# A model block: GELU FFNs, WKV mixing, mixture of experts, ALiBi attention

A Trainium2 kernel in raw Bass, and a series of changes to it. Each change is traced through the code, then its result is given.

The kernel takes 2 × 1024 tokens of width 256 through feed-forward, WKV, mixture-of-experts and causal attention layers, in groups of `GW` = 512 tokens. Each engine runs its own program inside one `nc.Block()`, and only semaphore counts order the engines against one another. The scalar engine's queue loads `x`, the sync engine loads weights and attention operands, the tensor engine multiplies float16 high and low parts into PSUM banks, and the scalar, vector and GPSIMD engines do activations, normalisation and copies. Attention runs in `NQ` = 8 units of four heads: while the tensor engine computes scores for unit `u`, it interleaves the 32 row-maximum blocks of unit `u + 1`, which the vector engine reduces from `mid`. Operand buffers alternate between two parities, so the next unit is loaded while the current one is consumed.

## The inputs

The reference program's inputs, by name, type and shape:

~~~text
L0_attn_x: float32 [2, 1024, 256]
L0_attn_W_key: float32 [64, 256]
L0_attn_W_value: float32 [64, 256]
L0_attn_W_output: float32 [256, 64]
L0_attn_W_shift: float32 [256, 256]
L0_attn_gate: float32 [256]
L0_attn_time_decay: float32 [64]
L0_attn_time_first: float32 [64]
L0_attn_ln_gamma: float32 [256]
L0_attn_ln_beta: float32 [256]
L0_ffn_W0: float32 [1024, 256]
L0_ffn_bias0: float32 [1024]
L0_ffn_W1: float32 [256, 1024]
L0_ffn_bias1: float32 [256]
L1_attn_Wq: float32 [256, 256]
L1_attn_bq: float32 [256]
L1_attn_Wk: float32 [256, 256]
L1_attn_bk: float32 [256]
L1_attn_Wv: float32 [256, 256]
L1_attn_bv: float32 [256]
L1_attn_Wo: float32 [256, 256]
L1_attn_bo: float32 [256]
L1_ffn_gate_w: float32 [8, 256]
L1_ffn_expert_fc1: float32 [8, 176, 256]
L1_ffn_expert_fc2: float32 [8, 176, 256]
L1_ffn_expert_proj: float32 [8, 256, 176]
L1_ffn_shared_fc1: float32 [704, 256]
L1_ffn_shared_fc2: float32 [704, 256]
L1_ffn_shared_proj: float32 [256, 704]
L1_ffn_shared_gate_w: float32 [1, 256]
~~~

## The kernel

This version passes the check below. Parts that the changes do not touch are left out, as marked.

~~~python
from contextlib import ExitStack
import math
import numpy as np
import concourse.bass as bass
from concourse import mybir
F32, F16 = mybir.dt.float32, mybir.dt.float16
ALU, ACT, AX = mybir.AluOpType, mybir.ActivationFunctionType, mybir.AxisListType
P = 128
B, T, D = 2, 1024, 256
KD = D // P
GT = 4
GW = GT * P
NG = B * T // GW
FF = 1024
FC = FF // P
NST = 64
NE, FE, FS = 8, 176, 704
FM = NE * FE + FS
MC = -(-FM // P)
ML = FM - (MC - 1) * P
NR = NE + 1
H = 16
DH = D // H
TT = T // P
HH = H // 2
QH = 4
NQ = B * H // QH
VW = DH + 1
KR = 4 + 3 * DH
KM = 96
QC = T // 512
MU = QH * TT
SS = 16.0
MASK = -60000.0
EPS = 1e-5
WS = 2.0 ** 8
US = 2.0 ** 4
CS = 2.0 ** 8
SEL = US / (WS * CS)
O_W0 = 0
O_W1 = O_W0 + KD * FF
O_SH = O_W1 + FC * D
O_WK = O_SH + KD * D
O_WV = O_WK + KD * NST
O_WO = O_WV + KD * NST
O_RT = O_WO + D
O_F1 = O_RT + 32
O_F2 = O_F1 + KD * FM
O_PR = O_F2 + KD * FM
O_AQ = O_PR + MC * D
O_AK = O_AQ + KD * D
O_AV = O_AK + KD * D
O_AO = O_AV + KD * D
WCOLS = O_AO + KD * D
WCH = 1000
RING = 4
SHARED = 49 * 1024
NCHUNK = WCOLS // WCH
NWG = NCHUNK // RING
assert WCOLS % WCH == 0 and NCHUNK % RING == 0
S_B0, S_LW, S_U, S_BQ, S_BK = 0, FC, FC + 1, FC + 2, FC + 4
SCOLS = FC + 6
R_B1, R_G, R_GAM, R_BET, R_BV, R_BO = range(6)
def block_kernel(nc, x_in, w_in, small_in, rows_in, ident_in, sel_in, order_in, masks_in, alibi_in, out):
    ctx = ExitStack()
    with ctx:
        def sb(name, shape, dt):
            return ctx.enter_context(nc.sbuf_tensor(name, shape, dt))
        def sem(name):
            return ctx.enter_context(nc.semaphore(name))
# ... lines 71 to 129 left out
        R = wkv_part("R", [P, 2, GT, D], F32)
# ... lines 131 to 139 left out
        zrstd = sb("zrstd", [P, GT], F32)
        kb = wkv_part("kb", [NST, GW], F32)
        wkv = wkv_part("wkv", [NST, GW], F32)
        decay = sb("decay", [NST, 1], F32)
        decayw = wkv_part("decayw", [NST, GW], F32)
        nu = sb("nu", [NST, 1], F32)
        st32 = wkv_part("st32", [NST, 2, GW], F32)
        sth = wkv_part("sth", [NST, 2, GW], F16)
        stl = wkv_part("stl", [NST, 2, GW], F16)
        def by_chunk(v):
            return v.rearrange("p (q j c) -> p q j c", q=QC, j=QH)
        qop = [by_chunk(att_part("qop", [P, QC * QH * 512], F16)), by_chunk(xTh[:].rearrange("p k c -> p (k c)"))]
        kop = [by_chunk(att_part("kop", [P, QC * QH * 512], F16)), by_chunk(xTl[:].rearrange("p k c -> p (k c)"))]
        vals = att_part("vals", [P, B * 2 * TT * HH * VW], F32)
        vals_by = vals.rearrange("p (m t h c) -> p m t h c", m=B * 2, t=TT, h=HH)
        prob_t = att_part("prob_t", [P, 2, QH * 512], F32).rearrange("p a (j c) -> p a j c", j=QH)
        rest = prob_t.rearrange("p a j c -> p (a j c)")
        p32 = rest[:, 0:2 * GW].rearrange("p (a c) -> p a c", a=2)
        psplit = rest[:, 2 * GW:4 * GW].bitcast(F16).rearrange("p (a h c) -> p a h c", a=2, h=2)
        att = stage_raw[:].rearrange("p (t d) -> p t d", d=QH * DH)
        o32 = t16[:].rearrange("p a b -> p (a b)").bitcast(F32)
        mxs = sb("mxs", [P, MU], F32)
        mneg = sb("mneg", [P, QC, MU // QC], F16)
        vq = hT[:, 1:1 + 2 * TT * QH * VW * 2 // GW + 1, :].rearrange("p a b -> p (a b)").bitcast(F32)[
            :, 0:2 * TT * QH * VW].rearrange("p (a t r) -> p a t r", a=2, t=TT)
        mT = hT[0:MU // QC, 0, :].rearrange("p (a h c) -> p a h c", a=2, h=QC)
        masks = sb("masks", [P, 2, P], F16)
        rec = sb("rec", [P, GT, QH], F32)
        bq4 = sb("bq4", [P, KD], F32)
        low_banks = [ctx.enter_context(nc.psum_tensor(f"bank{i}", [P, 512], F32)) for i in range(2)]
        mid = ctx.enter_context(nc.psum_tensor("mid", [P, 4, 512], F32))
        bank = [low_banks[0][:], low_banks[1][:]] + [mid[:, i, :] for i in range(4)]
        ybank = ctx.enter_context(nc.psum_tensor("ybank", [P, 2, 512], F32))
        tp = bank[0].bitcast(F16).rearrange("p (k c) -> p k c", k=KD)
        order4 = order[:].unsqueeze(1).to_broadcast([P, GT, NE])
        tp2 = bank[1].bitcast(F16).rearrange("p (k c) -> p k c", k=KD)
        x_in_done = sem("x_in_done")
        const_done = sem("const_done")
        w_in_done = [sem(f"w_in_done{i}") for i in range(RING)]
        w_high = sem("w_high")
        w_low = sem("w_low")
        set_done = sem("set_done")
        pool_set = sem("pool_set")
        x_done = sem("x_done")
        stat_done = sem("stat_done")
        aggr_done = sem("aggr_done")
        wait_carrier = sem("wait_carrier")
# ... lines 187 to 241 left out
        bq_done = sem("bq_done")
        qk_ready = sem("qk_ready")
        p32_done = sem("p32_done")
        ph_done = sem("ph_done")
        pl_done = sem("pl_done")
        v_ready = sem("v_ready")
        v_done = sem("v_done")
        scratch_done = [sem(f"scratch_done{i}") for i in range(2)]
        pos_done = sem("pos_done")
        fill_done = sem("fill_done")
        vones_done = sem("vones_done")
        vq_done = sem("vq_done")
        op_in = [sem(f"op_in{i}") for i in range(2)]
        ql_in = [sem(f"ql_in{i}") for i in range(2)]
        m_in = [[sem(f"m_in{i}{h}") for h in range(QC)] for i in range(2)]
        s_ready = sem("s_ready")
        mx_done = sem("mx_done")
        mneg_done = sem("mneg_done")
        mt_ready = sem("mt_ready")
# ... lines 261 to 275 left out
        op_dram = nc.dram_tensor("scratch_operands", [2, B * 2, KR * HH, T], F16).ap()
        RT_STEPS = 16
        def tokens(g, t=0, n=GW):
            return bass.ds(g * GW + t * P, n)
        def tiles(g, t=0, n=GT):
            return bass.ds(g * GT + t, n)
        def W(parts, col, n, rows_=P):
            return parts[0:rows_, col:col + n]
        def row(i, n):
            return rows[:, i:i + 1, :].to_broadcast([P, n, D])
        def pe_transpose_high(pe, n):
            pe.wait_ge(nh_done, n + 1)
            for t in range(GT):
                for k in range(KD):
                    last = nc.tensor.transpose(tp[:, k, t * P:(t + 1) * P], nh[:, t, k * P:(k + 1) * P], ident[:])
            last.then_inc(th_ready, 1)
        def pe_transpose_low(pe, n, ns):
            pe.wait_ge(nl_done, ns + 1)
            pe.wait_ge(xTh_done, n + 1)
            for t in range(GT):
                for k in range(KD):
                    last = nc.tensor.transpose(tp[:, k, t * P:(t + 1) * P], nl[:, t, k * P:(k + 1) * P], ident[:])
            last.then_inc(tl_ready, 1)
        def pe_router(pe, ns, g):
            pe.wait_ge(xTl_done, ns + 1)
            for t in range(GT):
                for i, (xs, ws) in enumerate(((xTh, wh), (xTh, wl), (xTl, wh))):
                    for k in range(KD):
                        last = nc.tensor.matmul(bank[0][:, t * NR:(t + 1) * NR], xs[:, k, tokens(g, t, P)],
                                                W(ws, O_RT + k * NR, NR), start=(i == 0 and k == 0),
                                                stop=(i == 2 and k == KD - 1))
            last.then_inc(rt_ready, 1)
        def pe_transpose_routes(pe, m):
            pe.wait_ge(ch_done, m + 1)
            for t in range(GT):
                last = nc.tensor.transpose(tp[0:2 * NR, 0, t * P:(t + 1) * P], ch[:, t, :], ident[:])
            last.then_inc(ct_ready, 1)
        def pe_ffn(pe, n, f, g, steps):
            pe.wait_ge(xTh_done, n + 1)
            def hidden(c):
                for k in range(KD):
                    for i, ws in enumerate((wh, wl)):
                        last = nc.tensor.matmul(bank[2 + c % 4], W(ws, O_W0 + k * FF + c * P, P),
                                                xTh[:, k, tokens(g)], start=(k == 0 and i == 0),
                                                stop=(k == KD - 1 and i == 1))
                last.then_inc(h_ready, 1)
            def project(c):
                pe.wait_ge(gelu_done, FC * f + c + 1)
                if c == 0:
                    pe.wait_ge(x_done, n + 1)
                    pe.wait_ge(w_low, 5)
                for t in range(GT):
                    for i, ws in enumerate((wh, wl)):
                        last = nc.tensor.matmul(ybank[:, t // 2, (t % 2) * D:(t % 2 + 1) * D],
                                                hT[:, c, t * P:(t + 1) * P], W(ws, O_W1 + c * D, D),
                                                start=(c == 0 and i == 0 and t % 2 == 0),
                                                stop=(c == FC - 1 and i == 1), skip_group_check=True)
                if c == FC - 1:
                    last.then_inc(y_ready, 1)
            for c in range(FC):
                hidden(c)
                if c >= 2:
                    project(c - 2)
                for step in steps.get(c, ()):
                    step(pe)
            project(FC - 2)
            project(FC - 1)
        def pe_moe(pe, n, ns, m, g, steps):
            def hidden(c):
# ... lines 345 to 355 left out
                nc.tensor.matmul(bank[1][0:rows_, :], sel[:, c * P:c * P + rows_], cT[:],
                                 start=True, stop=True).then_inc(C_ready, 1)
            def project(c):
                rows_ = P if c < MC - 1 else ML
# ... lines 360 to 426 left out
        def act_round(act, n):
            act.wait_ge(n32_done, n + 1)
            if not isinstance(n, int) or n:
                act.wait_ge(th_ready, n)
            nc.scalar.copy(nh[:], n32[:]).then_inc(nh_done, 1)
        def act_high_out(act, n, g):
            act.wait_ge(th_ready, n + 1)
            nc.scalar.copy(xTh[:, :, tokens(g)], tp).then_inc(xTh_done, 1)
        def act_exp_routes(act, m):
            act.wait_ge(dl_done, m + 1)
            nc.scalar.activation(er[:], dl[:], ACT.Exp).then_inc(er_done, 1)
        def act_routes_out(act, m):
            act.wait_ge(ct_ready, m + 1)
            nc.scalar.copy(cT[:], tp[0:2 * NR, 0, :]).then_inc(cT_done, 1)
        def act_weights(act, r):
            for j in range(RING):
                act.wait_ge(w_in_done[j], 16 * (r + 1))
                nc.scalar.activation(wh[:, bass.ds((RING * r + j) * WCH, WCH)], stage[:, j, :], ACT.Copy,
                                     scale=WS).then_inc(w_high, 1)
# ... lines 446 to 462 left out
        def act_wkv(act, q):
# ... lines 464 to 472 left out
            for j in range(2):
# ... lines 474 to 478 left out
                nc.scalar.copy(sth[:, j, :], st32[:, j, :]).then_inc(sth_done, 1)
        def dve_normalise(dve, n, g, first=False):
            dve_moments(dve, n, g, first)
            dve_scale(dve, n, g)
        def dve_moments(dve, n, g, first=False):
            dve.wait_ge(x_done, 1 if first else n - 2)
            for t in range(GT):
# ... lines 486 to 502 left out
        def dve_low(dve, n, ns):
            dve.wait_ge(nh_done, n + 1)
            if not isinstance(ns, int) or ns:
                dve.wait_ge(tl_ready, ns)
            nc.vector.tensor_tensor(nl[:], n32[:], nh[:], ALU.subtract).then_inc(nl_done, 1)
        def dve_low_out(dve, ns, g):
            dve.wait_ge(tl_ready, ns + 1)
            nc.vector.tensor_copy(xTl[:, :, tokens(g)], tp).then_inc(xTl_done, 1)
        def dve_skip(dve, n, j):
            dve.wait_ge(n32_done, n + 1)
            nc.vector.tensor_tensor(R[:, j, :, :], n32[:], omg[:].unsqueeze(1).to_broadcast([P, GT, D]),
                                    ALU.mult).then_inc(R_done, 1)
        def dve_routes(dve, m):
            at = [0]
            def step(ins):
                at[0] += 1
                ins.then_inc(rt_step, 1)
                dve.wait_ge(rt_step, RT_STEPS * m + at[0])
            def wide(v, n=NE):
                return v.unsqueeze(2).to_broadcast([P, GT, n])
# ... lines 523 to 595 left out
        def dve_wkv(dve, n, q, b):
# ... lines 597 to 650 left out
            for j in range(2):
                dve_sum(dve, n + j, 2 * b + j, 1 / WS)
        def pool_root(pool, n, src, dst, src_done, dst_done):
            pool.wait_ge(src_done, n + 1)
            nc.gpsimd.tensor_tensor(dst[:], src[:], mhalf[:], ALU.pow).then_inc(dst_done, 1)
        def pool_moe(pool, m, steps):
            for c in range(MC):
                rows_ = P if c < MC - 1 else ML
                pool.wait_ge(uh_done, MC * m + c + 1)
                nc.gpsimd.tensor_tensor(ul[0:rows_, c % 2, :], u32[0:rows_, c % 2, :], uh[0:rows_, c % 2, :],
                                        ALU.subtract).then_inc(ul_done, 1)
                for step in steps.get(c, ()):
                    step(pool)
        STEPS = [(qc, kt) for qc in reversed(range(QC)) for kt in range(4 * (qc + 1))]
        NS = len(STEPS)
        HEAVY = MU // QC
        M_SLOTS = {}
        for v in range(MU):
            slot = 2 + 28 * v // HEAVY if v < HEAVY else 31 + 17 * (v - HEAVY) // HEAVY
            M_SLOTS.setdefault(slot, []).append(v)
        M_OUT = sum(len(vs) for slot, vs in M_SLOTS.items() if slot < QH * (4 * QC + 2))
        HALF = 4 * QC
        def span(s):
            qc, kt = STEPS[s]
            return max(0, kt * P - qc * 512)
        def pe_qkv(pe, n, ns, a, g):
            pe.wait_ge(xTh_done, n + 1)
            pe.wait_ge(xTl_done, ns + 1)
            for i, off in enumerate((O_AQ, O_AK)):
                for m in range(KD):
# ... lines 681 to 683 left out
                    for k in range(KD):
                        for j, (ws, xs) in enumerate(((wh, xTh), (wh, xTl), (wl, xTh))):
                            last = nc.tensor.matmul(bank[2 + o % 2], W(ws, off + k * D + m * P, P),
                                                    xs[:, k, tokens(g)], start=(k == 0 and j == 0),
                                                    stop=(k == KD - 1 and j == 2))
# ... lines 689 to 691 left out
            for t in range(GT):
                for j, (xs, ws) in enumerate(((xTh, wh), (xTh, wl), (xTl, wh))):
                    for k in range(KD):
                        last = nc.tensor.matmul(ybank[:, t // 2, (t % 2) * D:(t % 2 + 1) * D], xs[:, k, tokens(g, t, P)],
                                                W(ws, O_AV + k * D, D), start=(j == 0 and k == 0),
                                                stop=(j == 2 and k == KD - 1))
# ... lines 698 to 724 left out
        PLACES = (((0, 2), (1,)), ((0, 1), (2,)))
        def sp_qkv(sp, a, b, j):
            for o in range(4):
                for part, done in ((0, ph_done), (1, pl_done)):
                    sp.wait_ge(done, 4 * a + o + 1 + 2 * part)
                    for place in PLACES[o // 2][part]:
                        row0 = (4 + place * DH) * HH
                        dst = op_dram[o // 2, bass.ds(2 * b + o % 2, 1), row0:row0 + P, j * GW:(j + 1) * GW]
                        sp.dma_start(dst.rearrange("m r n -> r (m n)"),
                                     psplit[:, o % 2, part, :]).then_inc(scratch_done[o % 2], 16)
        def sp_load(sp, i, par, c, q, done):
            op = (qop, kop)[c]
            src = op_dram[c, bass.ds(i, 1), :, q * 512:(q + 1) * 512].rearrange("m (r h) n -> r (m h) n", h=HH)
            sp.dma_start(op[par][0:KR, q, :, :], src[:, par * QH:(par + 1) * QH, :]).then_inc(done, 16)
        def sp_load_upper(sp, i, par):
            sp_load(sp, i, par, 1, 1, op_in[par])
            sp_load(sp, i, par, 0, 1, op_in[par])
        def sp_load_lower(sp, i, par):
            sp_load(sp, i, par, 1, 0, op_in[par])
            sp_load(sp, i, par, 0, 0, ql_in[par])
        def block_of(v):
            return v % HEAVY // GT, GT * (QC - 1 - v // HEAVY) + v % GT
        def pe_max_block(pe, u, par, v):
            j, qt = block_of(v)
            pe.wait_ge(mx_done, MU * u + v + 1)
            dst = mid[:, 2 * (v % 2):2 * (v % 2) + 2, :]
            n = (qt + 1) * P
            for q in range(-(-n // 512)):
                w = min(512, n - q * 512)
                nc.tensor.matmul(dst[:, q, 0:w], qop[par][0:KM, qt // GT, j, (qt % GT) * P:(qt % GT + 1) * P],
                                 kop[par][0:KM, q, j, 0:w], start=True, stop=False, skip_group_check=True)
            nc.tensor.matmul(dst[:, qt // 4, (qt % 4) * P:(qt % 4 + 1) * P], ident[:], masks[:, 0, :],
                             start=False, stop=True, skip_group_check=True).then_inc(s_ready, 1)
        def dve_max_block(dve, u, v):
            qt = block_of(v)[1]
            dve.wait_ge(s_ready, MU * u + v + 1)
            flat = mid[:, 2 * (v % 2):2 * (v % 2) + 2, :].rearrange("p a b -> p (a b)")
            nc.vector.tensor_reduce(mxs[:, v:v + 1], flat[:, 0:(qt + 1) * P], AX.X, ALU.max).then_inc(mx_done, 1)
        def dve_max_end(dve, u, h):
            dve.wait_ge(mx_done, MU * u + (h + 1) * HEAVY + 2)
            if not isinstance(u, int) or u:
                dve.wait_ge(mt_ready, 2 * u - 1 + h)
            nc.vector.tensor_scalar(mneg[:, h, :], mxs[:, h * HEAVY:(h + 1) * HEAVY], -1.0, None,
                                    ALU.mult).then_inc(mneg_done, 1)
        def pe_max_end(pe, u, h):
            pe.wait_ge(mneg_done, 2 * u + h + 1)
            if h:
                pe.wait_ge(att_done, 2 * u + 1)
                pe.wait_ge(mT_done, 2 * u + 1)
            elif not isinstance(u, int) or u:
                pe.wait_ge(mT_done, 2 * u)
            nc.tensor.transpose(ybank[0:HEAVY, 1, 0:P // 2].bitcast(F16), mneg[:, h, :], ident[:]).then_inc(mt_ready, 1)
        def act_max_end(act, u, par, h):
            act.wait_ge(mt_ready, 2 * u + h + 1)
            nc.scalar.copy(mT[:, par, h, :], ybank[0:HEAVY, 1, 0:P // 2].bitcast(F16)).then_inc(mT_done, 1)
        def sp_max_row(sp, u, par, h):
            sp.wait_ge(mT_done, 2 * u + h + 1)
            sp.dma_start(qop[par][KM:KM + 1, QC - 1 - h, :, :].rearrange("p j c -> p (j c)"),
                         mT[:, par, h, :]).then_inc(m_in[par][h], 16)
        def pe_scores(pe, u, par, s, j):
            qc, kt = STEPS[s]
            c0 = span(s)
            e = QH * s + j
            pe.wait_ge(exp_done, QH * NS * u + e + 1)
            diag = kt >= 4 * qc
            last = nc.tensor.matmul(bank[e % 2][:, c0:512],
                                    kop[par][0:KM + 1, kt // GT, j, (kt % GT) * P:(kt % GT + 1) * P],
                                    qop[par][0:KM + 1, qc, j, c0:512], start=True, stop=not diag,
                                    skip_group_check=True)
            if diag:
                last = nc.tensor.matmul(bank[e % 2][:, c0:c0 + P], ident[:], masks[:, 1, :], start=False, stop=True,
                                        skip_group_check=True)
            last.then_inc(st_ready, 1)
        def act_exp(act, u, s):
            c0 = span(s)
            act.wait_ge(pv_done, NS * u + s + 1)
            for j in range(QH):
                e = QH * s + j
                act.wait_ge(st_ready, QH * NS * u + e + 1)
                nc.scalar.activation(prob_t[:, s % 2, j, c0:512], bank[e % 2][:, c0:512], ACT.Exp,
                                     scale=1 / SS).then_inc(exp_done, 1)
        def pe_values(pe, u, par, s):
            qc, kt = STEPS[s]
            c0 = span(s)
            pe.wait_ge(exp_done, QH * NS * u + QH * (s + 1) + 2)
            for j in range(QH):
                last = nc.tensor.matmul(ybank[32 * j:32 * j + VW, 0, c0:512],
                                        vq[:, par, kt, j * VW:(j + 1) * VW],
                                        prob_t[:, s % 2, j, c0:512], start=(kt == 0), stop=(kt == 4 * qc + 3),
                                        skip_group_check=True)
            last.then_inc(pv_done, 1)
        def act_out(act, u, i):
            act.wait_ge(pv_done, NS * u + (HALF, NS)[i] + 2)
            nc.scalar.copy(o32, ybank[:, 0, :]).then_inc(o32_done, 1)
# ... lines 819 to 823 left out
        def dve_out(dve, u, i):
            dve.wait_ge(ot_ready, 2 * u + i + 1)
            ot = ybank[:, 1, :].rearrange("p (t j c) -> p t j c", t=GT, j=QH)
            nc.vector.reciprocal(rec[:], ot[:, :, :, DH]).then_inc(rec_done, 1)
            dve.wait_ge(rec_done, 2 * u + i + 1)
            dst = att[:, bass.ds(u * TT + (QC - 1 - i) * GT, GT), :].rearrange("p t (j c) -> p t j c", j=QH)
            nc.vector.tensor_tensor(dst, ot[:, :, :, 0:DH], rec[:].unsqueeze(3).to_broadcast([P, GT, QH, DH]),
                                    ALU.mult).then_inc(att_done, 1)
        def pe_unit(pe, u, par, i, nxt=True):
            pe.wait_ge(vq_done, u + 1)
            pe.wait_ge(m_in[par][0], 16 * (i + 1))
            for s in range(NS):
                if s == HALF:
                    pe.wait_ge(m_in[par][1], 16 * (i + 1))
                for j in range(QH):
                    pe_scores(pe, u, par, s, j)
                    for v in M_SLOTS.get(QH * s + j, ()) if nxt else ():
                        if v == 0:
                            pe.wait_ge(op_in[1 - par], 48 * (i + par + 1))
                        if v == HEAVY:
                            pe.wait_ge(ql_in[1 - par], 16 * (i + par + 1))
                        pe_max_block(pe, u + 1, 1 - par, v)
                if s == 1:
                    pe_max_end(pe, u, 1)
                if s == HALF and nxt:
                    pe_max_end(pe, u + 1, 0)
                if s == HALF + 1:
                    pe.wait_ge(mT_done, 2 * u + (3 if nxt else 2))
                    pe_out(pe, u, 0)
                if s >= 1:
                    pe_values(pe, u, par, s - 1)
            pe_values(pe, u, par, NS - 1)
            pe.wait_ge(att_done, 2 * u + 2)
            pe_out(pe, u, 1)
        def act_unit(act, u, par, nxt=True):
            for s in range(NS):
                act_exp(act, u, s)
# ... lines 861 to 863 left out
                    if nxt:
                        act_max_end(act, u + 1, 1 - par, 0)
                    act_out(act, u, 0)
            act_out(act, u, 1)
        def dve_unit(dve, u, nxt=True):
            if nxt:
                for v in range(HEAVY):
                    dve_max_block(dve, u + 1, v)
                dve_max_end(dve, u + 1, 0)
                for v in range(HEAVY, M_OUT):
                    dve_max_block(dve, u + 1, v)
            dve_out(dve, u, 0)
            if nxt:
                for v in range(M_OUT, MU):
                    dve_max_block(dve, u + 1, v)
                dve_max_end(dve, u + 1, 1)
            dve_out(dve, u, 1)
        def pe_att_project(pe, n, a, g):
            pe.wait_ge(ah_done, a + 1)
            for t in range(GT):
                for k in range(KD):
                    last = nc.tensor.transpose(tp[:, k, t * P:(t + 1) * P], nh[:, t, k * P:(k + 1) * P], ident[:])
            last.then_inc(ath_ready, 1)
            pe.wait_ge(al_done, a + 2)
            pe.wait_ge(aTh_done, a + 1)
            for t in range(GT):
                for k in range(KD):
                    last = nc.tensor.transpose(tp[:, k, t * P:(t + 1) * P], nl[:, t, k * P:(k + 1) * P], ident[:])
            last.then_inc(atl_ready, 1)
            pe.wait_ge(aTl_done, a + 1)
            pe.wait_ge(x_done, n + 1)
            for t in range(GT):
                for j, (xs, ws) in enumerate(((xTh, wh), (xTh, wl), (xTl, wh))):
                    for k in range(KD):
                        last = nc.tensor.matmul(ybank[:, t // 2, (t % 2) * D:(t % 2 + 1) * D], xs[:, k, tokens(g, t, P)],
                                                W(ws, O_AO + k * D, D), start=(j == 0 and k == 0),
                                                stop=(j == 2 and k == KD - 1))
            last.then_inc(y_ready, 1)
        def att_rows(b, j):
            return att[:, bass.ds(b * (H // QH) * TT, H // QH * TT), :].rearrange(
                "p (q t) c -> p t q c", t=TT)[:, j * GT:(j + 1) * GT, :, :]
        def quads(v):
            return v[:].rearrange("p t (q c) -> p t q c", c=QH * DH)
        def act_att_project(act, a, b, j):
            act.wait_ge(al_done, a + 1)
# ... lines 909 to 912 left out
            act.wait_ge(ath_ready, a + 1)
            nc.scalar.copy(xTh[:, :, tokens(2 * b + j)], tp).then_inc(aTh_done, 1)
        def dve_att_project(dve, n, a, b, j):
            dve.wait_ge(ah_done, a + 1)
            nc.vector.tensor_tensor(quads(nl), att_rows(b, j), quads(nh), ALU.subtract).then_inc(al_done, 1)
            dve.wait_ge(atl_ready, a + 1)
            nc.vector.tensor_copy(xTl[:, :, tokens(2 * b + j)], tp).then_inc(aTl_done, 1)
            dve.wait_ge(y_ready, n + 1)
            for h in range(2):
# ... lines 922 to 928 left out
        SPLIT = {4: 0, 8: 4, 12: 5, 16: 9, 20: 13}
        def moe_prepare(parts, at):
            return {at + c: [step] for c, step in parts.items()}
        def merged(*lists):
            out = {}
            for steps in lists:
                for c, todo in steps.items():
                    out.setdefault(c, []).extend(todo)
            return out
        def pe_next(n, ns):
            return {3: lambda e: pe_transpose_high(e, n), 5: lambda e: pe_transpose_low(e, n, ns)}
        def act_next(n, g):
            return {1: lambda e: act_round(e, n), 3: lambda e: act_high_out(e, n, g)}
        def dve_next(n, ns, g):
            return {0: lambda e: dve_moments(e, n, g), 1: lambda e: dve_scale(e, n, g),
                    2: lambda e: dve_low(e, n, ns), 5: lambda e: dve_low_out(e, ns, g)}
        def pool_next(n):
            return {0: lambda e: pool_root(e, n, ve, rstd, ve_done, rstd_done)}
        LAST_AT = [1 + 5 * k for k in range(NG - 1)]
        block = ctx.enter_context(nc.Block())
        @block.sync
        def _(sp):
            sp.dma_start(small[:], small_in).then_inc(const_done, 16)
            sp.dma_start(rows[:], rows_in).then_inc(const_done, 16)
            sp.dma_start(ident[:], ident_in).then_inc(const_done, 16)
            for j in range(RING):
                sp.dma_start(stage[:, j, :], w_in[:, j * WCH:(j + 1) * WCH]).then_inc(w_in_done[j], 16)
            sp.dma_start(sel[:], sel_in).then_inc(const_done, 16)
            sp.dma_start(order[:], order_in).then_inc(const_done, 16)
            sp.dma_start(masks[:], masks_in).then_inc(const_done, 16)
            with sp.Fori(1, NWG) as r:
                for j in range(RING):
                    sp.wait_ge(w_low, RING * r + j - (RING - 1))
                    sp.dma_start(stage[:, j, :], w_in[:, bass.ds((RING * r + j) * WCH, WCH)]).then_inc(w_in_done[j], 16)
            sp.wait_ge(x_done, 17)
            for c in range(2):
                sp.dma_start(op_dram[c, :, 0:4 * HH, :], alibi_in[c]).then_inc(pos_done, 16)
                sp.sem_inc(scratch_done[c], 48)
            with sp.Fori(0, B) as b:
                for j in range(2):
                    sp_qkv(sp, 2 * b + j, b, j)
            sp.wait_ge(pos_done, 32)
            for par in range(2):
                sp.wait_ge(scratch_done[par], 48 * (2 * NG + 1))
            for par in range(2):
                sp.wait_ge(fill_done, 2 * par + 2)
                sp_load_upper(sp, 0, par)
                sp_load_lower(sp, 0, par)
            sp_max_row(sp, 0, 0, 0)
            sp_max_row(sp, 0, 0, 1)
            with sp.Fori(0, NQ // 2 - 1) as i:
                for par in range(2):
                    u = 2 * i + par
                    sp.wait_ge(st_ready, QH * (NS * u + HALF))
                    sp_load_upper(sp, i + 1, par)
                    sp_max_row(sp, u + 1, 1 - par, 0)
                    sp.wait_ge(st_ready, QH * NS * (u + 1))
                    sp_load_lower(sp, i + 1, par)
                    sp_max_row(sp, u + 1, 1 - par, 1)
            sp_max_row(sp, NQ - 1, 1, 0)
            sp_max_row(sp, NQ - 1, 1, 1)
            for g in range(NG):
                sp.wait_ge(x_done, 22 + g)
                sp.dma_start(out[g * GW:(g + 1) * GW, :].rearrange("(t p) d -> p t d", p=P),
                             x[:, g * GT:(g + 1) * GT, :]).then_inc(out_done, 16)
            sp.wait_ge(out_done, 16 * NG)
        @block.gpsimd
        def _(pool):
            nc.gpsimd.memset(mhalf[:], -0.5).then_inc(pool_set, 1)
            pool.wait_ge(pool_set, 1)
            with pool.Fori(0, 5) as n:
                pool_root(pool, n, ve, rstd, ve_done, rstd_done)
            with pool.Fori(0, B) as b:
                pool_root(pool, 5 + 2 * b, ve, rstd, ve_done, rstd_done)
                for j in range(2):
                    pool_root(pool, 2 * b + j, zve, zrstd, zve_done, zrstd_done)
                pool_root(pool, 6 + 2 * b, ve, rstd, ve_done, rstd_done)
            with pool.Fori(9, 13) as n:
                pool_root(pool, n, ve, rstd, ve_done, rstd_done)
            with pool.Fori(0, NG - 1) as g:
                pool_moe(pool, g, moe_prepare(pool_next(13 + g), 1))
            pool_moe(pool, NG - 1, merged(*[moe_prepare(pool_next(16 + k), at) for k, at in enumerate(LAST_AT)]))
            pool.wait_ge(x_done, 17)
            nc.gpsimd.memset(kop[0], 1.0).then_inc(fill_done, 1)
            nc.gpsimd.memset(qop[0], 0.0).then_inc(fill_done, 1)
            pool_root(pool, 19, ve, rstd, ve_done, rstd_done)
            def pool_values(i, par):
                nc.gpsimd.tensor_copy(vq[:, par, :, :],
                                      vals_by[:, bass.ds(i, 1), :, par * QH:(par + 1) * QH, :].rearrange(
                                          "p m t h c -> p (m t) (h c)")).then_inc(vq_done, 1)
            pool.wait_ge(v_done, NG + 1)
            nc.gpsimd.memset(kop[1], 1.0).then_inc(fill_done, 1)
            nc.gpsimd.memset(qop[1], 0.0).then_inc(fill_done, 1)
            pool.wait_ge(vones_done, 1)
            for par in range(2):
                pool_values(0, par)
            with pool.Fori(0, NQ // 2 - 1) as i:
                for par in range(2):
                    pool.wait_ge(pv_done, NS * (2 * i + par + 1) + 2)
                    pool_values(i + 1, par)
            pool_root(pool, 20, ve, rstd, ve_done, rstd_done)
            with pool.Fori(0, NG - 1) as g:
                pool_moe(pool, NG + g, moe_prepare(pool_next(21 + g), 1))
            pool_moe(pool, 2 * NG - 1, {})
        @block.tensor
        def _(pe):
            pe.wait_ge(const_done, 6 * 16)
            pe.sem_inc(pv_done, 2)
            pe_transpose_high(pe, 0)
            pe.wait_ge(w_low, 3)
            with pe.Fori(0, NG - 1) as g:
                pe_ffn(pe, g, g, g, {4: [lambda e: pe_transpose_high(e, g + 1)]})
            pe_ffn(pe, 3, 3, 3, {4: [lambda e: pe_transpose_high(e, 4)], 6: [lambda e: pe_transpose_low(e, 4, 0)]})
            with pe.Fori(0, B) as b:
                pe.wait_ge(xTl_done, 2 * b + 1)
                pe_transpose_high(pe, 5 + 2 * b)
                pe_transpose_low(pe, 5 + 2 * b, 1 + 2 * b)
                pe_wkv(pe, 4 + 2 * b, 2 * b, 2 * b, b)
                pe_transpose_high(pe, 6 + 2 * b)
                pe_transpose_low(pe, 6 + 2 * b, 2 + 2 * b)
            pe.wait_ge(xTl_done, SPLIT[8] + 1)
            with pe.Fori(0, NG - 1) as g:
                pe_ffn(pe, 8 + g, 4 + g, g, {4: [lambda e: pe_transpose_high(e, 9 + g)]})
            pe_ffn(pe, 11, 7, 3, {4: [lambda e: pe_transpose_high(e, 12)],
                                  6: [lambda e: pe_transpose_low(e, 12, SPLIT[12])]})
            def pe_moe_layer(n0, m0, last):
                s0 = SPLIT[n0]
                pe_router(pe, s0, 0)
                pe_transpose_routes(pe, m0)
                with pe.Fori(0, NG - 1) as g:
                    pe_moe(pe, n0 + g, s0 + g, m0 + g, g, merged(
                        moe_prepare(pe_next(n0 + g + 1, s0 + g + 1), 1),
                        {8: [lambda e: pe_router(e, s0 + g + 1, g + 1)],
                         14: [lambda e: pe_transpose_routes(e, m0 + g + 1)]}))
                pe_moe(pe, n0 + NG - 1, s0 + NG - 1, m0 + NG - 1, NG - 1, last)
            pe_moe_layer(12, 0, merged(*[moe_prepare(pe_next(16 + k, SPLIT[16] + k), at)
                                         for k, at in enumerate(LAST_AT)]))
            pe.wait_ge(xTl_done, SPLIT[16] + 3)
            pe_transpose_high(pe, 19)
            pe_transpose_low(pe, 19, SPLIT[16] + 3)
            pe.wait_ge(x_done, 17)
            with pe.Fori(0, NG) as g:
                pe_qkv(pe, 16 + g, SPLIT[16] + g, g, g)
            pe.wait_ge(v_done, NG + 1)
            pe.wait_ge(op_in[0], 48)
            pe.wait_ge(ql_in[0], 16)
            for v in range(MU):
                pe_max_block(pe, 0, 0, v)
            pe_max_end(pe, 0, 0)
            pe.wait_ge(vones_done, 1)
            with pe.Fori(0, NQ // 2 - 1) as i:
                pe_unit(pe, 2 * i, 0, i)
                pe_unit(pe, 2 * i + 1, 1, i)
            pe_unit(pe, NQ - 2, 0, NQ // 2 - 1)
            pe_unit(pe, NQ - 1, 1, NQ // 2 - 1, nxt=False)
            with pe.Fori(0, NG) as g:
                pe_att_project(pe, 16 + g, g, g)
            pe_transpose_high(pe, 20)
            pe_transpose_low(pe, 20, SPLIT[20])
            pe_moe_layer(20, NG, {})
        @block.scalar
        def _(act):
            for g in range(NG):
                act.dma_start(x[:, g * GT:(g + 1) * GT, :],
                              x_in[g * GW:(g + 1) * GW, :].rearrange("(t p) d -> p t d", p=P)).then_inc(x_in_done, 16)
            act.sem_inc(exp_done, 2)
            act_weights(act, 0)
            act.wait_ge(const_done, 6 * 16)
            nc.scalar.activation(eg[:], rows[:, R_G, :], ACT.Exp, scale=-1.0).then_inc(act_set, 1)
            nc.scalar.activation(decay[:], small[0:NST, S_LW:S_LW + 1], ACT.Exp).then_inc(act_set, 1)
            nc.scalar.activation(nu[:], small[0:NST, S_U:S_U + 1], ACT.Exp).then_inc(act_set, 1)
            nc.scalar.activation(bq4[:], small[:, S_BQ:S_BQ + KD], ACT.Copy, scale=SS / math.sqrt(DH)).then_inc(act_set, 1)
            nc.scalar.copy(ident32[:], ident[:]).then_inc(act_set, 1)
            act_round(act, 0)
            act_high_out(act, 0, 0)
            act_weights(act, 1)
            with act.Fori(0, NG - 1) as g:
                act_round(act, g + 1)
                act_ffn(act, g, {4: [lambda e: act_high_out(e, g + 1, g + 1)]})
                act_weights(act, g + 2)
            act_round(act, 4)
            act_ffn(act, 3, {4: [lambda e: act_high_out(e, 4, 0)]})
            act.wait_ge(set_done, 4)
            with act.Fori(0, B) as b:
                act_round(act, 5 + 2 * b)
                act_high_out(act, 5 + 2 * b, 2 * b + 1)
                act_wkv(act, 2 * b)
                act_round(act, 6 + 2 * b)
                act_high_out(act, 6 + 2 * b, (2 * b + 2) % NG)
            with act.Fori(0, NG - 1) as g:
                act_round(act, g + 9)
                act_ffn(act, g + 4, {4: [lambda e: act_high_out(e, g + 9, g + 1)]})
            act_round(act, 12)
            act_ffn(act, 7, {4: [lambda e: act_high_out(e, 12, 0)]})
            def act_moe_layer(n0, m0, last):
                act_exp_routes(act, m0)
                act_routes_out(act, m0)
                with act.Fori(0, NG - 1) as g:
                    act_moe(act, m0 + g, merged(
                        moe_prepare(act_next(n0 + g + 1, g + 1), 1),
                        {8: [lambda e: act_exp_routes(e, m0 + g + 1)],
                         MC - 1: [lambda e: act_routes_out(e, m0 + g + 1)]}))
                act_moe(act, m0 + NG - 1, last)
            act_moe_layer(12, 0, merged(*[moe_prepare(act_next(16 + k, k), at) for k, at in enumerate(LAST_AT)]))
            act_round(act, 19)
            act_high_out(act, 19, 3)
            with act.Fori(0, NG) as a:
                act_qkv(act, a)
            act_max_end(act, 0, 0, 0)
            with act.Fori(0, NQ // 2 - 1) as i:
                act_unit(act, 2 * i, 0)
                act_unit(act, 2 * i + 1, 1)
            act_unit(act, NQ - 2, 0)
            act_unit(act, NQ - 1, 1, nxt=False)
            with act.Fori(0, B) as b:
                for j in range(2):
                    act_att_project(act, 2 * b + j, b, j)
            act_round(act, 20)
            act_high_out(act, 20, 0)
            act_moe_layer(20, NG, {})
        @block.vector
        def _(dve):
            nc.vector.memset(decayw[:], 1.0).then_inc(set_done, 1)
            dve.wait_ge(x_in_done, 16 * NG)
            dve.sem_inc(x_done, 1)
            dve.sem_inc(mx_done, 2)
            dve.sem_inc(pl_done, 2)
            dve.sem_inc(v_done, 1)
            dve.sem_inc(al_done, 1)
            dve.sem_inc(att_done, 1)
            dve_normalise(dve, 0, 0, first=True)
            dve_weights(dve, 0)
            dve.wait_ge(act_set, 5)
# ... lines 1162 to 1172 left out
            with dve.Fori(0, NG - 1) as g:
                dve_normalise(dve, g + 1, g + 1, first=True)
                dve_ffn_sum(dve, g, g, g)
                dve_weights(dve, g + 2)
# ... lines 1177 to 1233 left out
def packed(i):
    def cols(w, chunks):
        return w.reshape(chunks, P, -1).transpose(1, 0, 2).reshape(P, -1)
# ... lines 1237 to 1271 left out
    scaled = np.tile(slopes, B).astype(np.float64) * SS
# ... lines 1273 to 1283 left out
def kernel(**inputs):
# ... lines 1285 to 1288 left out
    args = [nc.dram_tensor(k, a.shape, mybir.dt.from_np(a.dtype), kind="ExternalInput").ap() for k, a in arrays.items()]
    out = nc.dram_tensor("out_x", (B * T, D), F32, kind="ExternalOutput").ap()
# ... lines 1291 to 1294 left out
~~~

## The check

Each version is built for the chip and then run in the instruction-level simulator with its race detector on. The run must end, and the outputs must be finite and agree with the reference within bounds. A version can fail by a data race (a PSUM bank conflict among them), a semaphore race, a deadlock, NaN or inf, wrong values, a read of memory that it has not written, or a refusal by the build. The simulator fills memory that was never written with NaN and refuses most reads of bytes that still belong to an earlier tile.

## Change 1, to the kernel above

~~~diff
--- before.py
+++ after.py
@@ -1037,8 +1037,8 @@
             pe_transpose_high(pe, 0)
             pe.wait_ge(w_low, 3)
             with pe.Fori(0, NG - 1) as g:
-                pe_ffn(pe, g, g, g, {4: [lambda e: pe_transpose_high(e, g + 1)]})
-            pe_ffn(pe, 3, 3, 3, {4: [lambda e: pe_transpose_high(e, 4)], 6: [lambda e: pe_transpose_low(e, 4, 0)]})
+                pe_ffn(pe, g, g, g, {5: [lambda e: pe_transpose_high(e, g + 1)]})
+            pe_ffn(pe, 3, 3, 3, {5: [lambda e: pe_transpose_high(e, 4)], 7: [lambda e: pe_transpose_low(e, 4, 0)]})
             with pe.Fori(0, B) as b:
                 pe.wait_ge(xTl_done, 2 * b + 1)
                 pe_transpose_high(pe, 5 + 2 * b)
@@ -1048,9 +1048,10 @@
                 pe_transpose_low(pe, 6 + 2 * b, 2 + 2 * b)
             pe.wait_ge(xTl_done, SPLIT[8] + 1)
             with pe.Fori(0, NG - 1) as g:
-                pe_ffn(pe, 8 + g, 4 + g, g, {4: [lambda e: pe_transpose_high(e, 9 + g)]})
-            pe_ffn(pe, 11, 7, 3, {4: [lambda e: pe_transpose_high(e, 12)],
-                                  6: [lambda e: pe_transpose_low(e, 12, SPLIT[12])]})
+                pe_ffn(pe, 8 + g, 4 + g, g, {5: [lambda e: pe_transpose_high(e, 9 + g)]})
+            pe_ffn(pe, 11, 7, 3, {5: [lambda e: pe_transpose_high(e, 12)],
+                                  7: [lambda e: pe_transpose_low(e, 12, SPLIT[12])]})
+            pe.wait_ge(const_done, 4 * 16)
             def pe_moe_layer(n0, m0, last):
                 s0 = SPLIT[n0]
                 pe_router(pe, s0, 0)
~~~

In the four `pe_ffn` call sites, the tensor engine's `pe_transpose_high` and `pe_transpose_low` steps move one chunk later, and a wait for `const_done` at `4 * 16` is added before `pe_moe_layer`. Two things are to be checked: whether no `gelu_done` that `project` awaits before the moved transposes sits behind `act_high_out`'s wait for `th_ready`, and whether `tp` is rewritten only after its last reader.

In `pe_ffn`, chunk `c` runs `hidden(c)`, then `project(c - 2)`, then its steps. At key 5 the high transposes sit behind `project(3)`, which awaits `gelu_done` at `FC * f + 4`, the gelus of chunks 0 to 3. The `act_ffn` calls key `act_high_out` at chunk 4, after those four, and their `hidden` matmuls are already issued. At key 7 the low transposes sit behind `project(5)`, chunks 0 to 5; by then the key 5 step has raised the `th_ready` that `act_high_out` needs. No circle forms.

`tp` lies in `bank[0]`, while `hidden` writes `bank[2 + c % 4]` and `project` writes `ybank`. Before each high transpose but the one in `pe_ffn` at `n` = 8, the last reader is `act_high_out` for `n`, and `pe_ffn` opens with `pe.wait_ge(xTh_done, n + 1)`. At `n` = 8 the last reader is `dve_low_out`, which `pe.wait_ge(xTl_done, SPLIT[8] + 1)` awaits ahead of that loop. `pe_transpose_low` itself awaits `xTh_done` at 5 or 13. Its reader, `dve_low_out`, is awaited before the next write by `xTl_done` at 1 ahead of the WKV transposes and at 6 in `pe_router`.

The added `const_done` wait asks for 64, and this engine began by waiting for 96, so it returns at once.

Verdict: it passes the check.

Result: the version passed the check.

## Change 2, to the kernel above

~~~diff
--- before.py
+++ after.py
@@ -146,10 +146,8 @@
         st32 = wkv_part("st32", [NST, 2, GW], F32)
         sth = wkv_part("sth", [NST, 2, GW], F16)
         stl = wkv_part("stl", [NST, 2, GW], F16)
-        def by_chunk(v):
-            return v.rearrange("p (q j c) -> p q j c", q=QC, j=QH)
-        qop = [by_chunk(att_part("qop", [P, QC * QH * 512], F16)), by_chunk(xTh[:].rearrange("p k c -> p (k c)"))]
-        kop = [by_chunk(att_part("kop", [P, QC * QH * 512], F16)), by_chunk(xTl[:].rearrange("p k c -> p (k c)"))]
+        qop = att_part("qop", [P, QC, QH * 512], F16).rearrange("p q (j c) -> p q j c", j=QH)
+        kop = att_part("kop", [P, QC, QH * 512], F16).rearrange("p q (j c) -> p q j c", j=QH)
         vals = att_part("vals", [P, B * 2 * TT * HH * VW], F32)
         vals_by = vals.rearrange("p (m t h c) -> p m t h c", m=B * 2, t=TT, h=HH)
         prob_t = att_part("prob_t", [P, 2, QH * 512], F32).rearrange("p a (j c) -> p a j c", j=QH)
@@ -248,7 +246,7 @@
         v_done = sem("v_done")
         scratch_done = [sem(f"scratch_done{i}") for i in range(2)]
         pos_done = sem("pos_done")
-        fill_done = sem("fill_done")
+        ones_done = sem("ones_done")
         vones_done = sem("vones_done")
         vq_done = sem("vq_done")
         op_in = [sem(f"op_in{i}") for i in range(2)]
@@ -735,7 +733,7 @@
         def sp_load(sp, i, par, c, q, done):
             op = (qop, kop)[c]
             src = op_dram[c, bass.ds(i, 1), :, q * 512:(q + 1) * 512].rearrange("m (r h) n -> r (m h) n", h=HH)
-            sp.dma_start(op[par][0:KR, q, :, :], src[:, par * QH:(par + 1) * QH, :]).then_inc(done, 16)
+            sp.dma_start(op[64 * par:64 * par + KR, q, :, :], src[:, par * QH:(par + 1) * QH, :]).then_inc(done, 16)
         def sp_load_upper(sp, i, par):
             sp_load(sp, i, par, 1, 1, op_in[par])
             sp_load(sp, i, par, 0, 1, op_in[par])
@@ -746,13 +744,14 @@
             return v % HEAVY // GT, GT * (QC - 1 - v // HEAVY) + v % GT
         def pe_max_block(pe, u, par, v):
             j, qt = block_of(v)
+            r0 = 64 * par
             pe.wait_ge(mx_done, MU * u + v + 1)
             dst = mid[:, 2 * (v % 2):2 * (v % 2) + 2, :]
             n = (qt + 1) * P
             for q in range(-(-n // 512)):
                 w = min(512, n - q * 512)
-                nc.tensor.matmul(dst[:, q, 0:w], qop[par][0:KM, qt // GT, j, (qt % GT) * P:(qt % GT + 1) * P],
-                                 kop[par][0:KM, q, j, 0:w], start=True, stop=False, skip_group_check=True)
+                nc.tensor.matmul(dst[:, q, 0:w], qop[r0:r0 + KR, qt // GT, j, (qt % GT) * P:(qt % GT + 1) * P],
+                                 kop[r0:r0 + KR, q, j, 0:w], start=True, stop=False, skip_group_check=True)
             nc.tensor.matmul(dst[:, qt // 4, (qt % 4) * P:(qt % 4 + 1) * P], ident[:], masks[:, 0, :],
                              start=False, stop=True, skip_group_check=True).then_inc(s_ready, 1)
         def dve_max_block(dve, u, v):
@@ -779,7 +778,8 @@
             nc.scalar.copy(mT[:, par, h, :], ybank[0:HEAVY, 1, 0:P // 2].bitcast(F16)).then_inc(mT_done, 1)
         def sp_max_row(sp, u, par, h):
             sp.wait_ge(mT_done, 2 * u + h + 1)
-            sp.dma_start(qop[par][KM:KM + 1, QC - 1 - h, :, :].rearrange("p j c -> p (j c)"),
+            row0 = 64 * par + KR
+            sp.dma_start(qop[row0:row0 + 1, QC - 1 - h, :, :].rearrange("p j c -> p (j c)"),
                          mT[:, par, h, :]).then_inc(m_in[par][h], 16)
         def pe_scores(pe, u, par, s, j):
             qc, kt = STEPS[s]
@@ -787,9 +787,10 @@
             e = QH * s + j
             pe.wait_ge(exp_done, QH * NS * u + e + 1)
             diag = kt >= 4 * qc
+            r0 = 64 * par
             last = nc.tensor.matmul(bank[e % 2][:, c0:512],
-                                    kop[par][0:KM + 1, kt // GT, j, (kt % GT) * P:(kt % GT + 1) * P],
-                                    qop[par][0:KM + 1, qc, j, c0:512], start=True, stop=not diag,
+                                    kop[r0:r0 + KR + 1, kt // GT, j, (kt % GT) * P:(kt % GT + 1) * P],
+                                    qop[r0:r0 + KR + 1, qc, j, c0:512], start=True, stop=not diag,
                                     skip_group_check=True)
             if diag:
                 last = nc.tensor.matmul(bank[e % 2][:, c0:c0 + P], ident[:], masks[:, 1, :], start=False, stop=True,
@@ -970,8 +971,8 @@
             sp.wait_ge(pos_done, 32)
             for par in range(2):
                 sp.wait_ge(scratch_done[par], 48 * (2 * NG + 1))
+            sp.wait_ge(ones_done, 1)
             for par in range(2):
-                sp.wait_ge(fill_done, 2 * par + 2)
                 sp_load_upper(sp, 0, par)
                 sp_load_lower(sp, 0, par)
             sp_max_row(sp, 0, 0, 0)
@@ -1009,16 +1010,13 @@
                 pool_moe(pool, g, moe_prepare(pool_next(13 + g), 1))
             pool_moe(pool, NG - 1, merged(*[moe_prepare(pool_next(16 + k), at) for k, at in enumerate(LAST_AT)]))
             pool.wait_ge(x_done, 17)
-            nc.gpsimd.memset(kop[0], 1.0).then_inc(fill_done, 1)
-            nc.gpsimd.memset(qop[0], 0.0).then_inc(fill_done, 1)
+            nc.gpsimd.memset(kop.rearrange("p q j c -> p (q j c)"), 1.0).then_inc(ones_done, 1)
             pool_root(pool, 19, ve, rstd, ve_done, rstd_done)
             def pool_values(i, par):
                 nc.gpsimd.tensor_copy(vq[:, par, :, :],
                                       vals_by[:, bass.ds(i, 1), :, par * QH:(par + 1) * QH, :].rearrange(
                                           "p m t h c -> p (m t) (h c)")).then_inc(vq_done, 1)
             pool.wait_ge(v_done, NG + 1)
-            nc.gpsimd.memset(kop[1], 1.0).then_inc(fill_done, 1)
-            nc.gpsimd.memset(qop[1], 0.0).then_inc(fill_done, 1)
             pool.wait_ge(vones_done, 1)
             for par in range(2):
                 pool_values(0, par)
@@ -1075,6 +1073,7 @@
             for v in range(MU):
                 pe_max_block(pe, 0, 0, v)
             pe_max_end(pe, 0, 0)
+            pe.wait_ge(ones_done, 1)
             pe.wait_ge(vones_done, 1)
             with pe.Fori(0, NQ // 2 - 1) as i:
                 pe_unit(pe, 2 * i, 0, i)
~~~

Each pair of `qop` and `kop` buffers becomes one buffer whose partition halves start at `64 * par`, contracted over `KR` or `KR + 1` rows, with only `kop` filled beforehand. Two things are to be checked: whether every `qop` row that `pe_max_block` and `pe_scores` read is written first, and whether row `KR` of each `kop` half holds 1.0 whenever `pe_scores` reads it.

`KR` is 4 + 3 × 16 = 52, so `pe_max_block` reads `qop` rows 0–51 or 64–115. `sp_load` writes exactly those rows for all four heads of one chunk. Three loads raise `op_in` by 48 and the lower `qop` load raises `ql_in` by 16; the tensor engine waits for 48 before block 0, and for `ql_in` before any block that reads the lower `qop` chunk. `pe_scores` reads one row more, 52 or 116. `sp_max_row` writes it per chunk, and `pe_unit` awaits `m_in[par][0]` before the first step and `m_in[par][1]` at step `HALF`. Every row read has been written.

One GPSIMD memset sets all 128 partitions of `kop` to 1.0 and raises `ones_done`. The sync engine awaits it before its first `sp_load`, so loaded rows are not overwritten, and the tensor engine awaits it before the first `pe_unit`. Loads stop at rows 51 and 115, and `sp_max_row` writes only `qop`, so rows 52 and 116 of `kop` remain 1.0 through all units.

Both matmul operands start at partition 0 or 64, which are legal row tile starts.

Verdict: it passes the check.

Result: the version passed the check.

## Change 3, on top of change 2

~~~diff
--- before.py
+++ after.py
@@ -27,7 +27,6 @@
 NQ = B * H // QH
 VW = DH + 1
 KR = 4 + 3 * DH
-KM = 96
 QC = T // 512
 MU = QH * TT
 SS = 16.0
@@ -871,7 +870,7 @@
                 for v in range(HEAVY):
                     dve_max_block(dve, u + 1, v)
                 dve_max_end(dve, u + 1, 0)
-                for v in range(HEAVY, M_OUT):
+                for v in range(HEAVY, HEAVY + 6):
                     dve_max_block(dve, u + 1, v)
             dve_out(dve, u, 0)
             if nxt:
~~~

The unused-looking constant `KM` is deleted, and in `dve_unit` the loop before `dve_out(dve, u, 0)` ends at `HEAVY + 6`, while the loop after it starts at `M_OUT`. Two things are to be checked: whether the two loops together reduce every block from `HEAVY` to `MU` once, and whether `mx_done` reaches each count that `pe_max_block` awaits before `pe_out(pe, u, 0)`.

`HEAVY` is 16 and `MU` is 32. Slots from block 16 on are 31, 32, and so forth up to 46, and `M_OUT` counts slots below 4 × 10 = 40, which gives 25. The first loop now reduces blocks 16 to 21 and the second reduces 25 to 31. Blocks 22, 23 and 24 are never reduced, so their maxima would be stale and later counts short by three. That fault lies behind `dve_out`, and the program stops before it.

`mx_done` starts at 2 and gains one per block. Take `u` = 0: after unit 0's 32 blocks and blocks 0 to 21 of unit 1, it stands at 2 + 32 + 22 = 56. `pe_max_block` for block 24 sits in slot 39, step 9, and waits for 32 + 24 + 1 = 57.

`pe_out(pe, u, 0)` follows the slots of step `HALF + 1` = 9, so the tensor engine does not reach it. The vector engine is already in `dve_out(dve, u, 0)`, waiting for `ot_ready` at 1, which comes from that `pe_out`. The tensor engine waits for a reduction, and the vector engine waits for `pe_out`; neither can move.

Verdict: it deadlocks.

Result: the version deadlocked.

~~~text
DeadlockException: Deadlock detected!
simulate(): machine quiescent with 10 timeline(s) still parked — deadlock:
  Core 0: PE waits for DVE, DVE waits for PE.
  The program has branches, so an instruction said to be still to come may never run.
  Core 0: PE is stuck at I-3555 (Matmult, kernel.py:752): mx_done (Sem191) is 56 and must be >= 57. DVE I-9059 (TensorReduce, kernel.py:760) adds 1 on each pass of its loop, and DVE is stuck in that loop at I-9156; 86 more instructions would add to it.
  Core 0: DVE is stuck at I-9156 (Reciprocal, kernel.py:827): ot_ready (Sem199) is 0 and must be >= 1. PE I-3564 (Matmult, kernel.py:822) would add 1, but comes 7 instructions after I-3555, where PE is stuck; 7 more instructions would add to it.
[cut]
~~~

## Change 4, on top of change 2

~~~diff
--- before.py
+++ after.py
@@ -27,7 +27,6 @@
 NQ = B * H // QH
 VW = DH + 1
 KR = 4 + 3 * DH
-KM = 96
 QC = T // 512
 MU = QH * TT
 SS = 16.0
@@ -666,7 +665,6 @@
         for v in range(MU):
             slot = 2 + 28 * v // HEAVY if v < HEAVY else 31 + 17 * (v - HEAVY) // HEAVY
             M_SLOTS.setdefault(slot, []).append(v)
-        M_OUT = sum(len(vs) for slot, vs in M_SLOTS.items() if slot < QH * (4 * QC + 2))
         HALF = 4 * QC
         def span(s):
             qc, kt = STEPS[s]
@@ -871,11 +869,11 @@
                 for v in range(HEAVY):
                     dve_max_block(dve, u + 1, v)
                 dve_max_end(dve, u + 1, 0)
-                for v in range(HEAVY, M_OUT):
+                for v in range(HEAVY, HEAVY + 6):
                     dve_max_block(dve, u + 1, v)
             dve_out(dve, u, 0)
             if nxt:
-                for v in range(M_OUT, MU):
+                for v in range(HEAVY + 6, MU):
                     dve_max_block(dve, u + 1, v)
                 dve_max_end(dve, u + 1, 1)
             dve_out(dve, u, 1)
~~~

The constants `KM` and `M_OUT` are deleted, and `dve_unit` splits its later `dve_max_block` calls around `dve_out(dve, u, 0)` at `HEAVY + 6`. Two things are to be checked: whether the blocks reduced before `dve_out` raise `mx_done` to every count that `pe_max_block` awaits ahead of `pe_out(pe, u, 0)`, and whether the two loops cover each block from `HEAVY` to `MU` once.

`pe_unit` issues the blocks of unit `u + 1` by slot `QH * s + j`. Blocks 16 to 31 have slots 31 to 46, and `pe_out(pe, u, 0)` comes after the slots of step `HALF + 1` = 9, that is after slot 39. Nine late blocks, 16 to 24, are therefore issued ahead of it. `pe_max_block` awaits `mx_done` at `MU * u + v + 1`; the initial `sem_inc` of 2 means block `v` needs blocks up to `v - 2` reduced, so block 24 needs block 22.

Before `dve_out(dve, u, 0)` the vector engine reduces late blocks 16 to 21 only. With `u` = 0, `mx_done` is 2 + 32 + 22 = 56. Block 22 needs 55 and block 23 needs 56, and both go ahead; block 24 needs 57 and stops. The vector engine waits in `dve_out` for `ot_ready` at 1, which `pe_out` supplies after block 24, and block 22's reduction stands behind that wait. The circle is closed.

As to coverage, the ranges 16 to 21 and 22 to 31 take each block exactly once, but the second range is never entered.

Verdict: it deadlocks.

Result: the version deadlocked.

~~~text
DeadlockException: Deadlock detected!
simulate(): machine quiescent with 10 timeline(s) still parked — deadlock:
  Core 0: PE waits for DVE, DVE waits for PE.
  The program has branches, so an instruction said to be still to come may never run.
  Core 0: PE is stuck at I-3555 (Matmult, kernel.py:751): mx_done (Sem191) is 56 and must be >= 57. DVE I-9059 (TensorReduce, kernel.py:759) adds 1 on each pass of its loop, and DVE is stuck in that loop at I-9156; 95 more instructions would add to it.
  Core 0: DVE is stuck at I-9156 (Reciprocal, kernel.py:826): ot_ready (Sem199) is 0 and must be >= 1. PE I-3564 (Matmult, kernel.py:821) would add 1, but comes 7 instructions after I-3555, where PE is stuck; 7 more instructions would add to it.
[cut]
~~~

## Change 5, to the kernel above

~~~diff
--- before.py
+++ after.py
@@ -1149,7 +1149,6 @@
         @block.vector
         def _(dve):
             nc.vector.memset(decayw[:], 1.0).then_inc(set_done, 1)
-            dve.wait_ge(x_in_done, 16 * NG)
             dve.sem_inc(x_done, 1)
             dve.sem_inc(mx_done, 2)
             dve.sem_inc(pl_done, 2)
~~~

The vector engine's wait for `x_in_done` at `16 * NG` is removed from the start of its program, ahead of its first `sem_inc` of `x_done`. Two things are to be checked: whether the loads into `x` are complete before `dve_moments` first reads it, and whether every later access to `x` that is guarded by `x_done` is still ordered after those loads.

The scalar engine's program issues four `dma_start` loads into `x`, each adding 16 to `x_in_done`. Each load moves 512 × 256 × 4 bytes, 512 KiB; the Trainium skill, page "SBUF — State Buffer", puts a transfer at about 2 µs plus bytes over 436 GB/s, here above 3 µs. The vector engine now runs one `decayw` memset of 512 elements per partition, under a microsecond of streaming, then several `sem_inc` lines, then `dve_normalise(dve, 0, 0, first=True)`. There `dve_moments` waits for `x_done` at 1, a count that the vector engine has just given itself with `dve.sem_inc(x_done, 1)`. It reads group 0 of `x` before any load has landed, from bytes never written.

`x_done` used to follow the removed wait, so its first count implied that all 64 increments had arrived. It now implies nothing about the loads. Groups 1 to 3 enter `dve_normalise` with `first=True` as well and ask only for `x_done` at 1, so that guard does not order them after the loads either. Group 0 is met first. A chip could likewise take its moments from whatever SBUF held.

Verdict: it reads memory that it has not written, or goes out of bounds.

Result: the version read memory that it had not written, or went out of bounds.

~~~text
RuntimeError: Attempt to read data for sbuf tensor x (id: 7) accessed memory that's uninitialized
~~~
